# A change to a kernel

A Trainium2 kernel in raw Bass. Each change is traced through the code before it is run; then its result is given, and at the end why.

## The inputs

From the reference program:

~~~python
kernel_name = 'mk_perceiver_d1_seqx_r4_1b7396'
~~~

The reference program's inputs, by name, type and shape:

~~~text
x: float32 [4, 256, 256]
ctx_1024: float32 [4, 4096, 256]
mask_BxS2_bk0: bool [4, 4096]
L0_xattn_g1: float32 [256]
L0_xattn_b1: float32 [256]
L0_xattn_g2: float32 [256]
L0_xattn_b2: float32 [256]
L0_xattn_Wq: float32 [256, 1024]
L0_xattn_Wkv: float32 [256, 2048]
L0_xattn_Wout: float32 [1024, 256]
L0_attn_Qw: float32 [256, 256]
L0_attn_Kw: float32 [256, 256]
L0_attn_Vw: float32 [256, 256]
L0_ffn_wqkv: float32 [2, 256, 1536]
L0_ffn_q_scale: float32 [2, 64]
L0_ffn_k_scale: float32 [2, 64]
L0_ffn_wo: float32 [2, 512, 256]
L0_ffn_ln_g: float32 [2, 256]
L0_ffn_ln_b: float32 [2, 256]
L0_ffn_w1: float32 [2, 256, 1364]
L0_ffn_b1: float32 [2, 1364]
L0_ffn_w2: float32 [2, 682, 256]
L0_ffn_b2: float32 [2, 256]
~~~

## The kernel

This version passes the check below. Parts that the changes do not touch are left out, as marked.

~~~python
from contextlib import ExitStack
import numpy as np
import concourse.bass as bass
from concourse import mybir
F32 = mybir.dt.float32
F32R = mybir.dt.float32r
I32 = mybir.dt.int32
U8 = mybir.dt.uint8
ALU = mybir.AluOpType
ACT = mybir.ActivationFunctionType
X_AXIS = mybir.AxisListType.X
P = 128
BIG = 3.0e38
# ... lines 14 to 17 left out
H, DH = 16, 64
# ... lines 19 to 23 left out
NG = H // 2
GU = 2 * QT
TILES = B * QT
ITEMS = 1 + NCH
PLAN = 2 * ITEMS + 2
# ... lines 29 to 39 left out
def prepare_stage(nc, t, sems, args):
# ... lines 41 to 48 left out
    with nc.Block() as block:
# ... lines 50 to 69 left out
        def _(act):
            act.wait_ge(s["x_var"], 1)
            act.activation(t.x_std[:], t.x_mv[:, :, 1], ACT.Sqrt, bias=t.eps[:]).then_inc(s["x_std"], 1)
            for loaded, raw, (hi, lo) in weights:
                act.wait_ge(s[loaded], 16)
                act.activation(hi[:], raw[:], ACT.Copy).then_inc(s["hi_done"], 1)
# ... lines 76 to 80 left out
        def _(dve):
            dve.memset(t.mask8[:], 1)
# ... lines 83 to 93 left out
            then(dve.tensor_tensor_scan(upto, t.ones[0:B, :], flags, 0.0, ALU.mult, ALU.add))
            then(dve.tensor_scalar(place, flags, -1001.0, 1000.0, ALU.mult, ALU.add))
            then(dve.tensor_tensor(place, place, upto, ALU.add))
# ... lines 97 to 99 left out
            then(dve.tensor_tensor(hits, hits, t.first_key[:].unsqueeze(1).broadcast_to([B, NCH, NCH]), ALU.mult))
            then(dve.tensor_reduce(t.plan_rows[:, 0:NCH], hits, X_AXIS, ALU.add))
# ... lines 102 to 104 left out
            then(dve.tensor_scalar(slots, slots, t.next_slot[:], None, ALU.mult))
            then(dve.tensor_scalar(t.plan_rows[:, 2 * ITEMS:PLAN - 1], upto[:, NCH - 1:NCH], 1.0, None, ALU.add))
# ... lines 107 to 116 left out
            for k in range(TILES):
                dve.tensor_scalar(t.raw[:, 1 + k // QT, k % QT, :], t.x[:, k, :], t.x_mv[:, k, 0:1], t.x_rstd[:, k:k + 1],
                                  ALU.subtract, ALU.mult)
            dve.wait_ge(s["plan_moved"], 16)
            flat = t.plan_flat[:].rearrange("p (b c) -> p b c", b=B)
            for b in range(1, B):
                then(dve.tensor_tensor(flat[:, b, PLAN - 1:PLAN], flat[:, b - 1, PLAN - 1:PLAN],
                                       flat[:, b - 1, PLAN - 2:PLAN - 1], ALU.add))
            dve.tensor_copy(t.plan[:], t.plan_flat[:]).then_inc(s["plan_done"], 1)
            low_parts(dve, 0)
            low_parts(dve, 2)
            dve.wait_ge(s["params_loaded"], 64)
# ... lines 129 to 134 stand in the diff
        "stats_done", "var", "std", "rstd_done", "z_ready", "z_turned", "wide", "x_hi", "x_ready",
        "k_done", "k_hi", "k_ready", "v_done", "v_act", "v_dve",
        "s_done", "s_read", "bias_ready", "alpha_ready", "p_ready", "t_done", "pt_act", "pt_dve",
        "pv_done", "rescaled", "o_added", "dve_step", "pool_step",
        "o_norm", "o_turned", "ot_hi", "ot_lo", "out_done", "x_added")
    s = {n: sems(n) for n in names}
    tokens = args["ctx_1024"].rearrange("b n d -> (b n) d")
    mask_row = args["mask_BxS2_bk0"].rearrange("b (o n) -> o (b n)", o=1)
    wk = [w[:, :, 0:H * DH] for w in t.wkv]
    wv = [w[:, :, H * DH:2 * H * DH] for w in t.wkv]
    q_banks = [t.turn[0], t.turn[1], t.proj]
    k_banks = [t.proj[:], t.s_ps[0][:, 0:2, :].rearrange("p u n -> p (u n)"), t.turn[0][:], t.turn[1][:]]
    v_banks = [t.proj, t.turn[0], t.turn[1], t.proj]
    def counts(eng, b):
        n = eng.value_load(t.plan[0:1, bass.ds(b * PLAN + 2 * ITEMS, 1)], min_val=1, max_val=ITEMS)
        before = eng.value_load(t.plan[0:1, bass.ds(b * PLAN + 2 * ITEMS + 1, 1)], min_val=0, max_val=(B - 1) * ITEMS)
        return n, before
    def value_part(u):
        return t.v[:, u % 2, (u // 2) * 512:(u // 2 + 1) * 512]
    with nc.Block() as block:
        @block.sync
        def _(sp):
            with sp.Fori(0, B) as b:
                count, before = counts(sp, b)
                with sp.Fori(0, count) as i:
                    n = before + i
                    first_key = sp.value_load(t.plan[0:1, bass.ds(b * PLAN + i, 1)], min_val=0, max_val=B * CTX - CH)
                    sp.wait_ge(s["z_ready"], n + 1)
                    sp.dma_start(t.raw[:, 0, :, :], tokens[bass.ds(first_key, CH), :].rearrange("(t p) d -> p t d", p=P)).then_inc(s["raw_loaded"], 16)
                    sp.wait_ge(s["pen_used"], n + 1)
                    sp.dma_start(t.mask8[:, 0, :], mask_row[:, bass.ds(first_key, CH)].partition_broadcast(P)).then_inc(s["pen_loaded"], 16)
        @block.tensor
        def _(pe):
            def queries(b):
                pe.wait_ge(s["x_added"], 2 * b + 2)
                for u in range(4):
                    if u == 3:
                        pe.wait_ge(s["q_ready"], 4 * b + 1)
# ... lines 173 to 179 left out
            def turn_tokens(m):
                pe.wait_ge(s["z_ready"], m + 1)
                for kc in range(KC):
                    for kt in range(KT):
                        last = pe.transpose(t.proj[:, (kc * KT + kt) * P:(kc * KT + kt + 1) * P],
                                            t.z[:, kt, kc * P:(kc + 1) * P], t.ident[:])
                last.then_inc(s["z_turned"], 1)
            def project_keys(m, u):
                if u == 0:
                    pe.wait_ge(s["x_ready"], m + 1)
                if u == 1:
                    pe.wait_ge(s["s_read"], 8 * m + 1)
                for half in range(2):
                    mt = 2 * u + half
                    for kc in range(KC):
                        last = split_product(pe, k_banks[u][:, half * CH:(half + 1) * CH],
                                             [w[:, kc, mt * P:(mt + 1) * P] for w in wk],
                                             [x[:, kc, :] for x in t.xt], kc == 0, kc == KC - 1)
                last.then_inc(s["k_done"], 1)
            def project_values(n, u):
                if u == 0:
                    pe.wait_ge(s["k_ready"], 4 * n + 1)
                if u == 1 or u == 2:
                    pe.wait_ge(s["k_ready"], 4 * n + u + 2)
                if u == 3:
                    pe.wait_ge(s["v_act"], 2 * n + 1)
                for kc in range(KC):
                    last = split_product(pe, v_banks[u][:], [x[:, kc, u % 2 * P:(u % 2 + 1) * P] for x in t.xt],
                                         [w[:, kc, (u // 2) * 512:(u // 2 + 1) * 512] for w in wv], kc == 0, kc == KC - 1)
                last.then_inc(s["v_done"], 1)
            def scores(b, n, g):
                if g == 0:
                    pe.wait_ge(s["k_ready"], 4 * n + 2)
                    pe.wait_ge(s["q_ready"], 4 * b + 1)
# ... lines 214 to 221 left out
            def turn_probs(n, g):
                pe.wait_ge(s["p_ready"], 8 * n + g + 1)
                if g == 0:
                    pe.wait_ge(s["v_act"], 2 * n + 2)
                    pe.wait_ge(s["v_dve"], 2 * n + 1)
# ... lines 227 to 229 left out
                for u in range(GU):
                    for kt in range(KT):
                        last = pe.transpose(t.turn[u // 2][:, ((u % 2) * KT + kt) * P:((u % 2) * KT + kt + 1) * P],
                                            t.probs[g % 3][:, u, kt * P:(kt + 1) * P], t.ident[:])
                last.then_inc(s["t_done"], 1)
            def weighted_values(n, g):
                pe.wait_ge(s["pt_act"], 8 * n + g + 1)
                pe.wait_ge(s["pt_dve"], 8 * n + g + 1)
                pe.wait_ge(s["o_added"], 8 * n + g + NG)
# ... lines 239 to 244 left out
            def output_projection(b):
                pe.wait_ge(s["o_norm"], b + 1)
                for u in range(4):
                    if u >= 2:
                        pe.wait_ge(s["ot_lo"], 4 * b + u - 1)
                    for k in range(2):
                        for qt in range(QT):
                            last = pe.transpose(t.turn[u % 2][:, k * L + qt * P:k * L + (qt + 1) * P],
                                                t.onorm[:, qt, (2 * u + k) * P:(2 * u + k + 1) * P], t.ident[:])
                    last.then_inc(s["o_turned"], 1)
                pe.wait_ge(s["ot_lo"], 4 * b + 4)
                for qt in range(QT):
                    for k in range(8):
# ... lines 258 to 263 stand in the diff
            with pe.Fori(0, B) as b:
                count, before = counts(pe, b)
                pe.wait_ge(s["k_ready"], 4 * before + 1)
                queries(b)
# ... lines 268 to 293 stand in the diff
            def deviations(m):
                act.wait_ge(s["var"], m + 1)
                act.activation(t.std[:], t.mv[:, :, 1], ACT.Sqrt, bias=t.eps[:]).then_inc(s["std"], 1)
            def tokens_hi(m):
                act.wait_ge(s["wide"], m + 1)
                act.activation(t.xt[0][:].rearrange("p k n -> p (k n)"), t.wide[:].rearrange("p k n -> p (k n)"), ACT.Copy
                               ).then_inc(s["x_hi"], 1)
            def keys_hi(m, u):
                act.wait_ge(s["k_done"], 4 * m + u + 1)
                pair = k_banks[u].rearrange("p (m n) -> p m n", m=2)
                heads = t.kp[0:DH, 4 * u:4 * u + 4, :].rearrange("p (m o) n -> p m o n", o=2)
                act.activation(heads[:, :, 0, :], pair[0:DH], ACT.Copy)
                act.activation(heads[:, :, 1, :], pair[DH:P], ACT.Copy).then_inc(s["k_hi"], 1)
            def softmax_part(n, g):
                act.wait_ge(s["bias_ready"], 8 * n + g + 1)
                act.wait_ge(s["rescaled"], 8 * n + g + 1)
                act.activation(t.alpha[:, GU * g:GU * (g + 1)], t.mdiff[:, GU * g:GU * (g + 1)], ACT.Exp,
                               scale=0.125).then_inc(s["alpha_ready"], 1)
                for u in range(GU):
                    at = GU * g + u
                    last = act.activation(t.probs[g % 3][:, u, :], t.s_sb[g % 2][:, u, :], ACT.Exp,
                                          bias=t.mbias[:, at:at + 1], scale=0.125, accum_out=t.rowsum[:, at:at + 1])
                last.then_inc(s["p_ready"], 1)
            def store_turned(n, g):
                act.wait_ge(s["t_done"], 8 * n + g + 1)
                if g >= 3:
# ... lines 320 to 325 stand in the diff
                keys_hi(0, u)
            with act.Fori(0, B) as b:
                count, before = counts(act, b)
                for u in range(4):
                    act.wait_ge(s["q_done"], 4 * b + u + 1)
                    pair = q_banks[u % 3][:].rearrange("p (m n) -> p m n", m=2)
                    for o in range(2):
                        for half in (slice(0, DH), slice(DH, P)):
                            last = act.activation(t.qh[half, 4 * u + o:4 * u + 4:2, :], pair[o * DH:(o + 1) * DH], ACT.Copy)
# ... lines 335 to 360 stand in the diff
                                   ).then_inc(s["ot_hi"], 1)
        @block.gpsimd
        def _(pool):
            with pool.Fori(0, B) as b:
                count, before = counts(pool, b)
                with pool.Fori(0, count) as i:
                    n = pool.snap(before + i)
                    for g in range(NG):
                        cols = slice(GU * g, GU * (g + 1))
                        if g == 0:
                            pool.wait_ge(s["state_zero"], b + 1)
                        pool.wait_ge(s["alpha_ready"], 8 * n + g + 1)
                        pool.wait_ge(s["o_added"], 8 * n + g + 1)
                        pool.tensor_tensor(t.o[:, cols, :], t.o[:, cols, :],
                                           t.alpha[:, cols].unsqueeze(2).broadcast_to([P, GU, DH]), ALU.mult)
                        pool.tensor_tensor(t.den[:, cols], t.den[:, cols], t.alpha[:, cols], ALU.mult).then_inc(s["pool_step"], 1)
                        pool.wait_ge(s["pool_step"], 8 * n + g + 1)
                        pool.wait_ge(s["p_ready"], 8 * n + g + 1)
                        pool.tensor_tensor(t.den[:, cols], t.den[:, cols], t.rowsum[:, cols], ALU.add).then_inc(s["rescaled"], 1)
        @block.vector
        def _(dve):
            dve.memset(t.tick[:], 0.0).then_inc(s["s_read"], 2)
            dve.memset(t.pen[:], 0.0).then_inc(s["o_added"], NG)
            dve.memset(t.mbias[:], 0.0).then_inc(s["rescaled"], NG)
            dve.memset(t.mdiff[:], 0.0).then_inc(s["pen_used"], 1)
            dve.memset(t.mnew[:], 0.0).then_inc(s["x_added"], 2)
            def slot_of(buffer, slot):
                return buffer[:, bass.ds(slot, 1)].rearrange("p o k n -> p (o k) n")
            def statistics(m, slot):
                for k in range(KT):
                    last = dve.bn_stats(t.stats[:, k, :], slot_of(t.raw, slot)[:, k, :])
                last.then_inc(s["stats_done"], 1)
            def variances(m):
                dve.wait_ge(s["stats_done"], m + 1)
                dve.memset(t.tick[:, 1:2], 0.0)
                for k in range(KT):
                    last = dve.bn_aggr(t.mv[:, k, :], t.stats[:, k, :])
                last.then_inc(s["var"], 1)
            def inverse_deviations(m):
                dve.wait_ge(s["std"], m + 1)
                dve.reciprocal(t.rstd[:], t.std[:]).then_inc(s["rstd_done"], 1)
            def normalised(m, slot):
                dve.wait_ge(s["rstd_done"], m + 1)
                for k in range(KT):
                    last = dve.tensor_scalar(t.z[:, k, :], slot_of(t.raw, slot)[:, k, :], t.mv[:, k, 0:1], t.rstd[:, k:k + 1],
                                             ALU.subtract, ALU.mult)
                last.then_inc(s["z_ready"], 1)
            def gained(m, slot):
                dve.wait_ge(s["z_turned"], m + 1)
                gain = t.gains[:, bass.ds(slot, 1), :].rearrange("p o n -> p (o n)")
                for kc in range(KC):
                    last = dve.tensor_scalar(t.wide[:, kc, :], t.proj[:, kc * CH:(kc + 1) * CH], gain[:, kc:kc + 1],
                                             gain[:, KC + kc:KC + kc + 1], ALU.mult, ALU.add)
                last.then_inc(s["wide"], 1)
            def tokens_lo(m):
                dve.wait_ge(s["x_hi"], m + 1)
                dve.tensor_tensor(t.xt[1][:], t.wide[:], t.xt[0][:].bitcast(F32), ALU.subtract).then_inc(s["x_ready"], 1)
            def keys_lo(m, u):
                dve.wait_ge(s["k_hi"], 4 * m + u + 1)
                pair = k_banks[u].rearrange("p (m n) -> p m n", m=2)
                hi = t.kp[0:DH, 4 * u:4 * u + 4, :].rearrange("p (m o) n -> p m o n", o=2).bitcast(F32)
# ... lines 422 to 427 stand in the diff
            normalised(0, 1)
            gained(0, 1)
            tokens_lo(0)
            for u in range(2):
                keys_lo(0, u)
            with dve.Fori(0, B) as b:
                count, before = counts(dve, b)
                dve.memset(t.mstate[:], -BIG)
                dve.memset(t.den[:], 0.0)
                dve.memset(t.o[:], 0.0).then_inc(s["state_zero"], 1)
                for u in range(4):
                    dve.wait_ge(s["q_hi"], 4 * b + u + 1)
                    pair = q_banks[u % 3][:].rearrange("p (m n) -> p m n", m=2)
                    for o in range(2):
                        for half in (slice(0, DH), slice(DH, P)):
                            last = dve.tensor_tensor(t.ql[half, 4 * u + o:4 * u + 4:2, :], pair[o * DH:(o + 1) * DH],
                                                     t.qh[half, 4 * u + o:4 * u + 4:2, :].bitcast(F32), ALU.subtract)
                    last.then_inc(s["q_ready"], 1)
                with dve.Fori(0, count) as i:
                    n = dve.snap(before + i)
                    slot = dve.value_load(t.plan[0:1, bass.ds(b * PLAN + ITEMS + i, 1)], min_val=0, max_val=B)
                    for g in range(NG + 5):
                        if g >= 5:
                            cols = slice(GU * (g - 5), GU * (g - 4))
# ... lines 452 to 463 stand in the diff
                            if g >= 2:
                                dve.wait_ge(s["p_ready"], 8 * n + g - 1)
                            dve.memset(t.tick[:, 0:1], 0.0)
                            for u in range(GU):
                                at = GU * g + u
                                last = dve.tensor_tensor_reduce(
                                    out=t.s_sb[g % 2][:, u, :], in0=t.s_ps[g % 2][:, u, :], in1=t.pen[:], scale=1.0,
                                    scalar=t.mstate[:, at:at + 1], op0=ALU.add, op1=ALU.max, accum_out=t.mnew[:, at:at + 1])
                            last.then_inc(s["s_read"], 1)
                            dve.wait_ge(s["s_read"], 8 * n + g + 3)
                            dve.tensor_tensor(t.mdiff[:, cols], t.mstate[:, cols], t.mnew[:, cols], ALU.subtract)
# ... lines 475 to 507 stand in the diff
                dve.wait_ge(s["dve_step"], b + 1)
                dve.tensor_tensor(t.onorm[:].rearrange("p q (h d) -> p h q d", h=H),
                                  t.o[:].rearrange("p (h q) d -> p h q d", q=QT),
                                  t.inv[:].rearrange("p (h q) -> p h q", q=QT).unsqueeze(3).broadcast_to([P, H, QT, DH]),
                                  ALU.mult).then_inc(s["o_norm"], 1)
                for u in range(4):
                    dve.wait_ge(s["ot_hi"], 4 * b + u + 1)
                    out, hi = (o[:, 2 * u:2 * u + 2, :].rearrange("p k n -> p (k n)") for o in (t.ot[1], t.ot[0]))
                    dve.tensor_tensor(out, t.turn[u % 2][:], hi.bitcast(F32), ALU.subtract).then_inc(s["ot_lo"], 1)
                for qt in range(QT):
                    dve.wait_ge(s["out_done"], 2 * b + qt + 1)
                    x = t.x[:, bass.ds(b * QT + qt, 1), :].rearrange("p o n -> p (o n)")
                    dve.tensor_tensor(x, x, t.s_ps[qt][:, 0, :], ALU.add).then_inc(s["x_added"], 1)
def split_blocks(w, k, cols):
    return [part[:, k, cols] for part in w]
def attend_stage(nc, t, sems, args):
    s = {n: sems(n) for n in (
        "w_loaded", "w_hi", "w_ready", "mask_loaded", "step", "var", "std", "z_ready", "turned", "xt_hi", "xt_ready",
        "qk_done", "qk_hi", "qk_ready", "v_done", "v_act", "v_dve", "s_done", "s_read", "bias_ready", "p_ready",
        "t_done", "pt_ready", "pv_done", "x_done")}
    with nc.Block() as block:
# ... lines 529 to 534 left out
        def _(pe):
# ... lines 536 to 552 left out
            for pair in range(4):
# ... lines 554 to 559 left out
                last.then_inc(s["v_done"], 1)
# ... lines 561 to 568 left out
            for b in range(B):
                pe.wait_ge(s["p_ready"], b + 1)
                pe.wait_ge(s["v_act"], 2)
                pe.wait_ge(s["v_dve"], 2)
# ... lines 573 to 582 left out
        def _(act):
            act.wait_ge(s["var"], 1)
            act.activation(t.std[:], t.mv[:, :, 1], ACT.Sqrt, bias=t.eps[:]).then_inc(s["std"], 1)
            for k in range(3):
                act.wait_ge(s["w_loaded"], 48)
                act.activation(t.w[k][0][:], t.w_raw[k][:], ACT.Copy).then_inc(s["w_hi"], 1)
            for a in range(4):
                half, kc = a // 2, a % 2
                act.wait_ge(s["turned"], a + 1)
                act.activation(t.xt[0][:, kc, half * 512:half * 512 + 512], t.bank[a][:], ACT.Copy).then_inc(s["xt_hi"], 1)
            for c in range(8):
                half, which, mt = c // 4, c % 4 // 2, c % 2
                act.wait_ge(s["qk_done"], c + 1)
                act.activation((t.qt, t.kt)[which][0][:, mt, half * 512:half * 512 + 512], t.bank[(4 + c) % 8][:], ACT.Copy
                               ).then_inc(s["qk_hi"], 1)
            for pair in (0, 2):
                act.wait_ge(s["v_done"], pair + 1)
                act.activation(t.v[:, 2 * pair:2 * pair + 2, :].rearrange("p k n -> p (k n)"), t.bank[4 + pair][:], ACT.Copy
                               ).then_inc(s["v_act"], 1)
# ... lines 602 to 609 left out
        def _(dve):
# ... lines 611 to 615 left out
            for k in range(TILES):
                last = dve.bn_stats(t.stats[:, k, :], t.x[:, k, :])
            then(last)
            for k in range(TILES):
                last = dve.bn_aggr(t.mv[:, k, :], t.stats[:, k, :])
            last.then_inc(s["var"], 1)
            dve.wait_ge(s["std"], 1)
            then(dve.reciprocal(t.rstd[:], t.std[:]))
            for k in range(TILES):
                dve.tensor_scalar(t.z[:, k, :], t.x[:, k, :], t.mv[:, k, 0:1], t.rstd[:, k:k + 1], ALU.subtract, ALU.mult
# ... lines 626 to 639 left out
            for pair in (1, 3):
                dve.wait_ge(s["v_done"], pair + 1)
                dve.tensor_copy(t.v[:, 2 * pair:2 * pair + 2, :].rearrange("p k n -> p (k n)"), t.bank[4 + pair][:]
                                ).then_inc(s["v_dve"], 1)
            dve.wait_ge(s["mask_loaded"], 16)
            for b in range(B):
                dve.wait_ge(s["s_done"], b + 1)
                for qt in range(QT):
                    at = 2 * b + qt
                    last = dve.tensor_tensor_reduce(
                        out=t.s_sb[:, at, :], in0=t.bank[b][:, qt * L:(qt + 1) * L], in1=t.causal[:, qt, :], scale=1.0,
                        scalar=-BIG, op0=ALU.add, op1=ALU.max, accum_out=t.mx[:, at:at + 1])
                then(last)
                dve.tensor_scalar(t.bias[:, 2 * b:2 * b + 2], t.mx[:, 2 * b:2 * b + 2], -1.0 / 16.0, None, ALU.mult
# ... lines 654 to 658 left out
            for b in range(B):
                dve.wait_ge(s["pv_done"], b + 1)
                for qt in range(QT):
                    at = 2 * b + qt
                    last = dve.scalar_tensor_tensor(out=t.x[:, at, :], in0=t.bank[b][:, qt * D:(qt + 1) * D],
                                                    scalar=t.inv[:, at:at + 1], in1=t.x[:, at, :], op0=ALU.mult, op1=ALU.add)
# ... lines 665 to 681 left out
def transformer_stage(nc, t, sems, args, out):
    names = (
# ... lines 684 to 687 left out
        "o_turned", "o_hi", "o_ready", "e_done", "e_added", "half_stats", "stats_shifted", "var", "std", "mv_ready",
# ... lines 689 to 697 left out
    with nc.Block() as block:
        @block.sync
        def _(sp):
# ... lines 701 to 706 left out
            with sp.Fori(0, DEPTH) as l:
                def layer(name):
                    return args[f"L0_ffn_{name}"][bass.ds(l, 1)]
# ... lines 710 to 730 left out
                stats = t.stats[:].rearrange("p (b q) n -> p b q n", q=2)
                load(t.stats[1:P, :, 6:12], t.tail_stats[0:P - 1, :, :], "stats_shifted")
                load(stats[0:1, :, 1, 6:12], tails[P - 1:P, :, 0, :], "stats_shifted")
# ... lines 734 to 751 left out
        def _(pool):
            pool.memset(t.tick[:], 0.0)
# ... lines 754 to 758 left out
            def split(parts, raw, loads, base):
                hi, lo = parts
                pool.wait_ge(s["stage_loaded"], loads)
                pool.tensor_tensor(t.tick[:, 1:2], t.tick[:, 0:1], t.tick[:, 0:1], ALU.add)
# ... lines 763 to 770 left out
            with pool.Fori(0, DEPTH) as l:
                def cosines(i):
# ... lines 773 to 775 left out
                    for w in range(2):
                        last = pool.tensor_tensor(
                            t.cos_part[:, w, :, :], t.qk_sb[i % 2][:, w, :].rearrange("p (h d) -> p h d", h=LH),
                            t.cos[:, i % 2, w, :].unsqueeze(1).broadcast_to([P, LH, LDH]), ALU.mult)
# ... lines 780 to 782 left out
                for q in range(QT):
                    pool.tensor_tensor(t.cos[:, q], t.rot_cos[:, q], t.scales[:], ALU.mult)
                    for a, b in ((0, 32), (32, 0)):
                        last = pool.tensor_tensor(t.sin[:, q, :, a:a + 32], t.rot_sin[:, q, :, a:a + 32],
                                                  t.scales[:, :, b:b + 32], ALU.mult)
# ... lines 788 to 799 left out
                pool.tensor_tensor(t.y[:], t.y[:], t.b2[:].unsqueeze(1).broadcast_to([P, TILES, D]), ALU.add).then_inc(s["b2_added"], 1)
# ... lines 801 to 923 left out
        def _(act):
            act.wait_ge(s["first_var"], 1)
            act.activation(t.std[:], t.mv[:, :, 1], ACT.Sqrt, bias=t.eps[:]).then_inc(s["first_std"], 1)
            act.wait_ge(s["stage_loaded"], 16)
            act.activation(t.wqkv[0][:].rearrange("p k n -> p (k n)"), t.staging[:], ACT.Copy).then_inc(s["first_hi"], 1)
            with act.Fori(0, DEPTH) as l:
                def store_tile(i, w):
# ... lines 931 to 936 left out
                    act.activation(dst, t.bank[w][:], ACT.Copy).then_inc(s["qkv_copied"], 1)
# ... lines 938 to 946 left out
                def store_heads(i):
                    q = slice((i % 2) * P, (i % 2 + 1) * P)
                    for c in range(3):
                        act.wait_ge(s["c_done"], 24 * l + 3 * i + c + 1)
                        bank = t.bank[3 + c][:].rearrange("p (k n) -> p k n", k=4)
                        if c < 2:
                            act.activation(t.qh[:, 4 * c:4 * c + 4, q], bank, ACT.Copy).then_inc(s["c_hi"], 1)
                        else:
                            act.activation(t.kp[0:LDH, 0:LH:2, q], bank[0:LDH], ACT.Copy)
                            act.activation(t.kp[0:LDH, 1:LH:2, q], bank[LDH:P], ACT.Copy).then_inc(s["c_hi"], 1)
                def attend(b, j):
                    n = 32 * l + 8 * b
                    if j < LH + 2:
# ... lines 960 to 966 left out
                        if j >= 2 and j % 2:
# ... lines 968 to 971 left out
                            act.activation(t.pt[h % 2][:].rearrange("p k q -> p (k q)"), t.bank[3][:, 0:3 * P], ACT.Copy
                                           ).then_inc(s["pt_act"], 1)
                def store_output(b):
                    for q in range(QT):
                        act.wait_ge(s["o_turned"], 8 * l + 2 * b + q + 1)
                        act.activation(t.ot[0][:, q, :, :].rearrange("p k n -> p (k n)"), t.bank[(6, 3)[q]][:], ACT.Copy).then_inc(s["o_hi"], 1)
                for a in range(4):
                    half, kc = a // 2, a % 2
                    act.wait_ge(s["turned"], 8 * l + a + 1)
                    act.activation(t.xt[0][:, kc, 2 * half:2 * half + 2, kc:kc + L], halves(t.bank[a]), ACT.Copy).then_inc(s["xt_hi"], 1)
                for step in ACT_ORDER:
                    {"B": store_tile, "N": find_norms, "C": store_heads, "D": attend, "E": store_output}[step[0]](*step[1:])
                act.wait_ge(s["var"], l + 1)
                act.activation(t.std[:], t.mv[:, :, 1], ACT.Sqrt, bias=t.eps[:]).then_inc(s["std"], 1)
                for a in range(4):
                    half, kc = a // 2, a % 2
                    act.wait_ge(s["wide_ready"], 4 * l + a + 1)
                    act.activation(t.xt[0][:, kc, 2 * half:2 * half + 2, 0:L + kc], t.wide[:, kc, 2 * half:2 * half + 2, 0:L + kc],
                                   ACT.Copy).then_inc(s["xt_hi"], 1)
# ... lines 991 to 996 left out
                def hidden_hi(k):
# ... lines 998 to 1000 left out
                    act.activation(t.u[0][:, k % 6, :], t.hidden[k % 2][:], ACT.Copy).then_inc(s["u_hi"], 1)
# ... lines 1002 to 1007 left out
        def _(dve):
# ... lines 1009 to 1015 left out
            at_first(dve.memset(t.stats[:], 0.0))
            for k in (6, 9):
                last = dve.memset(t.stats[0:1, 0:TILES:2, k:k + 1], 64.0)
# ... lines 1019 to 1026 left out
            at_first(dve.reciprocal(t.rstd[:], t.std[:]))
            for k in range(TILES):
                dve.tensor_scalar(t.y[:, k, :], t.x[:, k, :], t.mv[:, k, 0:1], t.rstd[:, k:k + 1], ALU.subtract, ALU.mult
# ... lines 1030 to 1033 left out
            with dve.Fori(0, DEPTH) as l:
# ... lines 1035 to 1041 left out
                def rotate_tile(i, part):
                    if part == 3:
                        sine_part(i)
                    elif part == 4:
                        add_parts(i)
                def sine_part(i):
# ... lines 1048 to 1053 left out
                    for a, b in ((0, 32), (32, 0)):
                        for w in range(2):
                            last = dve.tensor_tensor(t.sin_part[:, w, :, a:a + 32], qk[:, w, :, b:b + 32],
                                                     t.sin[:, i % 2, w, a:a + 32].unsqueeze(1).broadcast_to([P, LH, 32]), ALU.mult)
                    last.then_inc(s["sin_part"], 1)
                def add_parts(i):
                    dve.wait_ge(s["sin_part"], 8 * l + i + 1)
                    dve.wait_ge(s["squared"], 8 * l + i + 1)
                    dve.tensor_reduce(t.sums[:, i % 2], t.squares[:].rearrange("p w (h d) -> p (w h) d", h=LH), X_AXIS, ALU.add
# ... lines 1063 to 1067 left out
                    dve.tensor_tensor(t.rot_q[i % 2][:], t.cos_part[:, 0].unsqueeze(2).broadcast_to([P, LH, 2, LDH]),
                                      t.sin_part[:, 0].unsqueeze(2).broadcast_to([P, LH, 2, LDH]), ALU.add)
                    k_view = t.rot_k[i % 2][:].rearrange("p (h d) -> p h d", h=LH)
                    dve.tensor_tensor(k_view, t.cos_part[:, 1], t.sin_part[:, 1], ALU.add).then_inc(s["summed"], 1)
                def divide_norms(i):
# ... lines 1073 to 1077 left out
                    dve.tensor_scalar(t.q_norm[:, i, :], t.inverses[:, 0:LH], 8.0, None, ALU.mult)
                    dve.tensor_tensor(k_view, k_view, t.inverses[:, LH:2 * LH].unsqueeze(2).broadcast_to([P, LH, LDH]), ALU.mult
# ... lines 1080 to 1092 left out
                def normalise(b, half):
# ... lines 1094 to 1096 left out
                    for q in range(QT):
                        last = dve.tensor_tensor(t.o[:, q, half * L:(half + 1) * L].rearrange("p (h d) -> p h d", h=4), o[:, q],
                                                 t.inv[:, :, q].unsqueeze(2).broadcast_to([P, 4, LDH]), ALU.mult)
                    last.then_inc(s["o_half"], 1)
                def attend(b, j):
                    n = 32 * l + 8 * b
                    if j < LH + 2:
                        if j == 7:
                            normalise(b, 0)
                        if j < LH:
# ... lines 1107 to 1110 left out
                            for q, cols, _ in keys_of(j):
                                last = dve.tensor_tensor_reduce(
                                    out=t.p[j % 4][:, cols], in0=t.bank[4 + j % 2][:, cols], in1=t.window[:, cols], scale=1.0,
                                    scalar=-BIG, op0=ALU.add, op1=ALU.max, accum_out=t.mx[:, j, q:q + 1])
                            last.then_inc(s["s_read"], 1)
                            dve.wait_ge(s["s_read"], n + j + 1)
                            dve.scalar_tensor_tensor(out=t.bias[:, j, :], in0=t.mx[:, j, :], scalar=-1.0,
                                                     in1=t.q_norm[:, 2 * b:2 * b + 2, j], op0=ALU.mult, op1=ALU.mult
# ... lines 1119 to 1128 left out
                def store_output(b):
# ... lines 1130 to 1133 left out
                    for q in range(QT):
                        dve.wait_ge(s["e_done"], 8 * l + 2 * b + q + 1)
                        dve.tensor_tensor(t.y[:, 2 * b + q, :], t.y[:, 2 * b + q, :], t.bank[7 - q][:, 0:D], ALU.add
                                          ).then_inc(s["e_added"], 1)
                    dve.wait_ge(s["e_added"], 8 * l + 2 * b + 2)
                    for k in (2 * b, 2 * b + 1):
                        dve.bn_stats(t.stats[:, k, 0:6], t.y[:, k, 0:P])
# ... lines 1141 to 1155 left out
                for k in range(TILES):
                    last = dve.bn_aggr(t.mv[:, k, :], t.stats[:, k, :])
                last.then_inc(s["var"], 1)
                dve.wait_ge(s["std"], l + 1)
                dve.reciprocal(t.mv[:, :, 1], t.std[:]).then_inc(s["mv_ready"], 1)
                dve.wait_ge(s["mv_ready"], l + 1)
                dve.scalar_tensor_tensor(out=t.edge[:], in0=t.mv[0:1, 0:TILES:2, 0], scalar=-1.0, in1=t.mv[0:1, 0:TILES:2, 1],
                                         op0=ALU.mult, op1=ALU.mult).then_inc(s["edge_row"], 1)
                for k in range(TILES):
                    dve.tensor_scalar(t.z[:, k, 0:P], t.y[:, k, 0:P], t.mv[:, k, 0:1], t.mv[:, k, 1:2], ALU.subtract, ALU.mult)
                dve.wait_ge(s["mv_shifted"], 32 * l + 32)
                for k in range(TILES):
                    last = dve.tensor_scalar(t.z[:, k, P:D], t.y[:, k, P:D], t.mv_up[:, k, 0:1], t.mv_up[:, k, 1:2], ALU.subtract, ALU.mult)
# ... lines 1169 to 1171 left out
                dve.tensor_scalar(t.wide[:, 1, :, 0], t.bank[4][:, 0:B], t.ln[:, 0, 1:2], t.ln[:, 1, 1:2], ALU.mult, ALU.add)
                for a in range(4):
                    half, kc = a // 2, a % 2
                    dve.wait_ge(s["turned"], 8 * l + 4 + a + 1)
                    dve.tensor_scalar(t.wide[:, kc, 2 * half:2 * half + 2, kc:kc + L], halves(t.bank[a]), t.ln[:, 0, kc:kc + 1],
                                      t.ln[:, 1, kc:kc + 1], ALU.mult, ALU.add).then_inc(s["wide_ready"], 1)
                for a in range(4):
                    half, kc = a // 2, a % 2
                    dve.wait_ge(s["xt_hi"], 8 * l + 4 + a + 1)
                    lo, hi, full = (x[:, kc, 2 * half:2 * half + 2, 0:L + kc] for x in (t.xt[1], t.xt[0], t.wide))
                    low_part(lo, full, hi).then_inc(s["xt_ready"], 1)
                def gate(k):
# ... lines 1184 to 1187 left out
                    dve.scalar_tensor_tensor(out=t.hidden[k % 2][:], in0=t.pairs[k % 3][1][:], scalar=t.b1[:, 0, k % 6:k % 6 + 1],
                                             in1=t.gelu[k % 2][:], op0=ALU.add, op1=ALU.mult).then_inc(s["gated"], 1)
# ... lines 1190 to 1192 left out
                def add_down(half):
                    if half == 0:
                        dve.wait_ge(s["b2_added"], l + 1)
                    for k in range(4):
                        tile = 4 * half + k
                        dve.wait_ge(s["down_done"], 8 * l + tile + 1)
                        dve.tensor_tensor(t.y[:, tile, :], t.y[:, tile, :], t.bank[(4, 7)[tile % 2]][:, 0:D], ALU.add
# ... lines 1200 to 1210 left out
            dve.tensor_tensor(t.x[:], t.x[:], t.y[:], ALU.add).then_inc(s["result"], 1)
def latent_stages(nc, t, whole, sem_maker, args, out, stages):
    with ExitStack() as ctx:
        def sb(name, shape, dt=F32):
            return ctx.enter_context(nc.sbuf_tensor(f"a_{name}", shape, dt))
# ... lines 1216 to 1223 left out
        t.stats, t.mv = sb("stats", [P, TILES, 6]), sb("mv", [P, TILES, 2])
        t.std, t.rstd, t.mx, t.bias, t.rowsum, t.inv = (sb(n, [P, TILES]) for n in ("std", "rstd", "mx", "bias", "rowsum", "inv"))
# ... lines 1226 to 1236 left out
    with ExitStack() as ctx:
        def sb(name, shape, dt=F32):
            return ctx.enter_context(nc.sbuf_tensor(f"f_{name}", shape, dt))
# ... lines 1240 to 1254 left out
        t.wide = work[:, 2048:2048 + 2 * B * (L + 2)].rearrange("p (k b n) -> p k b n", k=KC, b=B)
# ... lines 1256 to 1268 left out
        t.stats, t.tail_stats, t.mv, t.mv_up = sb("stats", [P, TILES, 12]), sb("tail_stats", [P, TILES, 6]), sb("mv", [P, TILES, 2]), sb("mv_up", [P, TILES, 2])
        t.std, t.rstd = sb("std", [P, TILES]), sb("rstd", [P, TILES])
# ... lines 1271 to 1276 left out
        t.tick, t.tick_dve = sb("tick", [P, 2]), sb("tick_dve", [P, 1])
# ... lines 1278 to 1280 left out
def program(nc, args, out, stages=3):
    with ExitStack() as whole:
# ... lines 1283 to 1285 left out
        def sem_maker(ctx, prefix):
            return lambda name: ctx.enter_context(nc.semaphore(f"{prefix}_{name}"))
# ... lines 1288 to 1290 left out
        with ExitStack() as ctx:
            def sb(name, shape, dt=F32):
                return ctx.enter_context(nc.sbuf_tensor(name, shape, dt))
# ... lines 1294 to 1297 left out
            t.raw, t.mask8 = sb("raw", [P, 1 + B, KT, D]), sb("mask8", [P, 1 + B, CH], U8)
            t.plan = sb("plan", [1, B * PLAN], I32)
            with ExitStack() as inner:
                def raw(name, shape, dt=F32):
                    return inner.enter_context(nc.sbuf_tensor(name, shape, dt))
# ... lines 1303 to 1317 left out
            t.wide = sb("wide", [P, KC, CH])
            t.xt = parts("xt", [P, KC, CH])
            t.pen = sb("pen", [P, CH])
            t.tick, t.tick_pool = sb("tick", [P, 3]), sb("tick_pool", [P, 2])
            t.stats, t.mv, t.std, t.rstd = sb("stats", [P, 2, 6]), sb("mv", [P, 2, 2]), sb("std", [P, 2]), sb("rstd", [P, 2])
# ... lines 1323 to 1333 left out
            t.turn = [ctx.enter_context(nc.psum_tensor(f"turn{k}", [P, 512], F32)) for k in range(2)]
            t.proj = ctx.enter_context(nc.psum_tensor("proj", [P, 512], F32))
# ... lines 1336 to 1347 left out
def constants():
# ... lines 1349 to 1352 left out
    seen = np.where(j <= i, 0.0, -BIG).astype(np.float32)
# ... lines 1354 to 1384 left out
~~~

## The check

Each version is built for the chip and then run in the instruction-level simulator with its race detector on. The run must end, and the outputs must be finite and agree with the reference within bounds. A version can fail by a data race, a semaphore race, a deadlock, NaN or inf, wrong values, a read of memory that it has not written, or a refusal by the build. The simulator fills memory that was never written with NaN and refuses most reads of bytes that still belong to an earlier tile.

## Change 1, to the kernel above

~~~diff
--- before.py
+++ after.py
@@ -129,6 +129,10 @@
             for slot in range(1 + B):
                 last = dve.tensor_copy(t.gains[:, slot, :], t.norm[:, 0 if slot == 0 else 1, :])
             then(last)
+PE_BETWEEN = {(1, 1): ["K2", "K3"], (2, 1): ["V0", "V1", "V2"], (3, 1): ["V3"], (5, 0): ["turn"], (7, 2): ["K0"], (8, 2): ["K1"]}
+ACT_BETWEEN = {(0, 1): ["K2", "K3"], (1, 1): ["V0"], (2, 0): ["V2"], (3, 0): ["std"], (6, 0): ["x"], (8, 2): ["K0"], (9, 2): ["K1"]}
+DVE_BETWEEN = {(1, 0): ["stats"], (1, 1): ["var", "K2", "K3"], (2, 1): ["V1"], (3, 1): ["V3"], (4, 0): ["rstd"], (4, 1): ["z"],
+               (5, 2): ["wide"], (6, 2): ["x"], (9, 2): ["K0"], (10, 2): ["pen", "K1"]}
 def cross_stage(nc, t, sems, args):
     names = (
         "raw_loaded", "pen_loaded", "pen_used", "q_done", "q_hi", "q_ready", "state_zero",
@@ -258,6 +262,17 @@
                         last = split_product(pe, t.s_ps[qt][:, 0, :], [o[:, k, qt * P:(qt + 1) * P] for o in t.ot],
                                              [w[:, k, :] for w in t.wout], k == 0, k == 7)
                     last.then_inc(s["out_done"], 1)
+            def prepare(b, n, what):
+                if what == "turn":
+                    pe.wait_ge(s["v_dve"], 2 * n + 2)
+                    turn_tokens(n + 1)
+                elif what[0] == "V":
+                    project_values(n, int(what[1]))
+                elif what in ("K0", "K1"):
+                    project_keys(n + 1, int(what[1]))
+                else:
+                    pe.wait_ge(s["q_ready"], 4 * b + 4)
+                    project_keys(n, int(what[1]))
             turn_tokens(0)
             for u in range(2):
                 project_keys(0, u)
@@ -268,26 +283,18 @@
                 with pe.Fori(0, count) as i:
                     n = pe.snap(before + i)
                     for j in range(NG + 4):
-                        if j == 5:
-                            pe.wait_ge(s["v_dve"], 2 * n + 2)
-                            turn_tokens(n + 1)
+                        for what in PE_BETWEEN.get((j, 0), ()):
+                            prepare(b, n, what)
                         if j < NG:
                             scores(b, n, j)
-                        if j == 1:
-                            pe.wait_ge(s["q_ready"], 4 * b + 4)
-                            for u in (2, 3):
-                                project_keys(n, u)
-                        if j == 2:
-                            for u in range(3):
-                                project_values(n, u)
-                        if j == 3:
-                            project_values(n, 3)
+                        for what in PE_BETWEEN.get((j, 1), ()):
+                            prepare(b, n, what)
                         if j >= 4:
                             weighted_values(n, j - 4)
                         if 2 <= j < NG + 2:
                             turn_probs(n, j - 2)
-                        if j == 7 or j == 8:
-                            project_keys(n + 1, j - 7)
+                        for what in PE_BETWEEN.get((j, 2), ()):
+                            prepare(b, n, what)
                 output_projection(b)
         @block.scalar
         def _(act):
@@ -320,6 +327,18 @@
                     act.wait_ge(s["pv_done"], 8 * n + g - 2)
                 act.activation(t.pt[g % 3][:, 0:2, :, :].rearrange("p u k q -> p (u k q)"), t.turn[0][:], ACT.Copy
                                ).then_inc(s["pt_act"], 1)
+            def prepare(n, what):
+                if what == "std":
+                    deviations(n + 1)
+                elif what == "x":
+                    tokens_hi(n + 1)
+                elif what[0] == "V":
+                    u = int(what[1])
+                    act.wait_ge(s["v_done"], 4 * n + u + 1)
+                    act.activation(value_part(u), v_banks[u][:], ACT.Copy).then_inc(s["v_act"], 1)
+                else:
+                    u = int(what[1])
+                    keys_hi(n + 1 if u < 2 else n, u)
             deviations(0)
             tokens_hi(0)
             for u in range(2):
@@ -335,26 +354,17 @@
                     last.then_inc(s["q_hi"], 1)
                 with act.Fori(0, count) as i:
                     n = act.snap(before + i)
-                    for g in range(NG + 2):
-                        if g == 2:
-                            act.wait_ge(s["v_done"], 4 * n + 3)
-                            act.activation(value_part(2), v_banks[2][:], ACT.Copy).then_inc(s["v_act"], 1)
-                        if g == 3:
-                            deviations(n + 1)
-                        if g == 6:
-                            tokens_hi(n + 1)
+                    for g in range(NG + 3):
+                        for what in ACT_BETWEEN.get((g, 0), ()):
+                            prepare(n, what)
                         if g < NG:
                             softmax_part(n, g)
-                        if g == 0:
-                            for u in (2, 3):
-                                keys_hi(n, u)
-                        if g == 1:
-                            act.wait_ge(s["v_done"], 4 * n + 1)
-                            act.activation(value_part(0), v_banks[0][:], ACT.Copy).then_inc(s["v_act"], 1)
-                        if g >= 2:
+                        for what in ACT_BETWEEN.get((g, 1), ()):
+                            prepare(n, what)
+                        if 2 <= g < NG + 2:
                             store_turned(n, g - 2)
-                        if g >= 8:
-                            keys_hi(n + 1, g - 8)
+                        for what in ACT_BETWEEN.get((g, 2), ()):
+                            prepare(n, what)
                 for u in range(4):
                     act.wait_ge(s["o_turned"], 4 * b + u + 1)
                     act.activation(t.ot[0][:, 2 * u:2 * u + 2, :].rearrange("p k n -> p (k n)"), t.turn[u % 2][:], ACT.Copy
@@ -422,6 +432,32 @@
                 lo = t.kp[DH:P, 4 * u:4 * u + 4, :].rearrange("p (m o) n -> p m o n", o=2)
                 dve.tensor_tensor(lo[:, :, 0, :], pair[0:DH], hi[:, :, 0, :], ALU.subtract)
                 dve.tensor_tensor(lo[:, :, 1, :], pair[DH:P], hi[:, :, 1, :], ALU.subtract).then_inc(s["k_ready"], 1)
+            def prepare(n, slot, what):
+                if what == "stats":
+                    dve.wait_ge(s["raw_loaded"], 16 * n + 16)
+                    dve.memset(t.tick[:, 2:3], 0.0)
+                    statistics(n + 1, slot)
+                elif what == "var":
+                    variances(n + 1)
+                elif what == "rstd":
+                    inverse_deviations(n + 1)
+                elif what == "z":
+                    normalised(n + 1, slot)
+                elif what == "wide":
+                    gained(n + 1, slot)
+                elif what == "x":
+                    tokens_lo(n + 1)
+                elif what == "pen":
+                    dve.wait_ge(s["pen_loaded"], 16 * n + 16)
+                    dve.tensor_scalar(t.pen[:], t.mask8[:, bass.ds(slot, 1), :].rearrange("p o n -> p (o n)"), -1.0, BIG,
+                                      ALU.add, ALU.mult).then_inc(s["pen_used"], 1)
+                elif what[0] == "V":
+                    u = int(what[1])
+                    dve.wait_ge(s["v_done"], 4 * n + u + 1)
+                    dve.tensor_copy(value_part(u), v_banks[u][:]).then_inc(s["v_dve"], 1)
+                else:
+                    u = int(what[1])
+                    keys_lo(n + 1 if u < 2 else n, u)
             statistics(0, 1)
             variances(0)
             inverse_deviations(0)
@@ -452,12 +488,8 @@
                             dve.wait_ge(s["pv_done"], 8 * n + g - 4)
                             dve.wait_ge(s["rescaled"], 8 * n + g - 4 + NG)
                             dve.tensor_tensor(t.o[:, cols, :], t.o[:, cols, :], t.pv_ps[:], ALU.add).then_inc(s["o_added"], 1)
-                        if g == 1:
-                            dve.wait_ge(s["raw_loaded"], 16 * n + 16)
-                            dve.memset(t.tick[:, 2:3], 0.0)
-                            statistics(n + 1, slot)
-                        if g == 4:
-                            inverse_deviations(n + 1)
+                        for what in DVE_BETWEEN.get((g, 0), ()):
+                            prepare(n, slot, what)
                         if g < NG:
                             cols = slice(GU * g, GU * (g + 1))
                             dve.wait_ge(s["s_done"], 8 * n + g + 1)
@@ -475,33 +507,16 @@
                             dve.tensor_scalar(t.mbias[:, cols], t.mnew[:, cols], -0.125, None, ALU.mult).then_inc(s["bias_ready"], 1)
                             dve.wait_ge(s["bias_ready"], 8 * n + g + 1)
                             dve.tensor_copy(t.mstate[:, cols], t.mnew[:, cols])
-                        if g == 1:
-                            variances(n + 1)
-                        if g == 4:
-                            normalised(n + 1, slot)
-                        if g == 1:
-                            for u in (2, 3):
-                                keys_lo(n, u)
-                        if g == 2 or g == 3:
-                            u = 2 * g - 3
-                            dve.wait_ge(s["v_done"], 4 * n + u + 1)
-                            dve.tensor_copy(value_part(u), v_banks[u][:]).then_inc(s["v_dve"], 1)
+                        for what in DVE_BETWEEN.get((g, 1), ()):
+                            prepare(n, slot, what)
                         if 2 <= g < NG + 2:
                             dve.wait_ge(s["t_done"], 8 * n + g - 1)
                             if g - 2 >= 3:
                                 dve.wait_ge(s["pv_done"], 8 * n + g - 4)
                             dve.tensor_copy(t.pt[(g - 2) % 3][:, 2:4, :, :].rearrange("p u k q -> p (u k q)"), t.turn[1][:]
                                             ).then_inc(s["pt_dve"], 1)
-                        if g == 5:
-                            gained(n + 1, slot)
-                        if g == 6:
-                            tokens_lo(n + 1)
-                        if g == 10:
-                            dve.wait_ge(s["pen_loaded"], 16 * n + 16)
-                            dve.tensor_scalar(t.pen[:], t.mask8[:, bass.ds(slot, 1), :].rearrange("p o n -> p (o n)"), -1.0, BIG,
-                                              ALU.add, ALU.mult).then_inc(s["pen_used"], 1)
-                        if g == 9 or g == 10:
-                            keys_lo(n + 1, g - 9)
+                        for what in DVE_BETWEEN.get((g, 2), ()):
+                            prepare(n, slot, what)
                 dve.wait_ge(s["o_added"], 8 * (before + count) + NG)
                 dve.wait_ge(s["rescaled"], 8 * (before + count) + NG)
                 dve.reciprocal(t.inv[:], t.den[:]).then_inc(s["dve_step"], 1)
~~~

### Trace

1. The hunks, in diff order.
   - Module level: three tables appear, `PE_BETWEEN`, `ACT_BETWEEN` and `DVE_BETWEEN`, keyed by (trip, position).
   - PE: a nested `prepare(b, n, what)`. It touches `proj`, `turn[0]`, `turn[1]`, `s_ps[0]`, and waits on `v_dve`, `q_ready` plus those inside the helpers.
   - PE loop: literal `if j == ...` blocks become table lookups at positions 0, 1 and 2.
   - ACT: a nested `prepare(n, what)` (`std`, `xt[0]`, `v`, `kp`; `v_done`, `v_act`).
   - ACT loop: lookups, range `NG + 2` becomes `NG + 3`, and `store_turned` gets an upper bound.
   - DVE: a nested `prepare(n, slot, what)` (`stats`, `mv`, `rstd`, `z`, `wide`, `xt[1]`, `pen`, `v`, `kp`, `tick`).
   - DVE loop: lookups at positions 0, 1 and 2.

2. PE order by hand. `NG = H // 2 = 8`, so j runs 0..11.
   - Before: j=5 turn ahead of scores; j=1 after scores K2, K3; j=2 V0, V1, V2; j=3 V3; j=7 and j=8 after `turn_probs`, keys 0 and 1 of n+1.
   - Table: (5,0) turn, (1,1) K2 K3, (2,1) V0 V1 V2, (3,1) V3, (7,2) K0, (8,2) K1.
   Position 0 stands ahead of `scores`, 1 between `scores` and `weighted_values`, 2 after `turn_probs`. At j=5 the turn still precedes scores(5). Every key lies below 12, so none goes unused. The sequence is the old one, item for item.

3. Does the string dispatch send each item to the right helper on PE? "turn" is tested by equality, `what[0] == "V"` is upper case, "K0"/"K1" call `project_keys(n + 1, ...)`, and the `else` gets only K2 and K3 with `project_keys(n, ...)`. The wait `pe.wait_ge(s["q_ready"], 4 * b + 4)` is now issued twice. `q_ready` only rises, four times per b, all from the DVE loop that precedes its inner `Fori`. The second wait is met as soon as it is reached; it clears nothing, and changes no count.

4. ACT order. Before, g ran 0..9: V2 at 2, std at 3 and x at 6, all ahead of softmax; K2 K3 at 0 and V0 at 1 after softmax; `store_turned` for g=2..9; keys of n+1 at g=8 and 9 at the end.
   - Table: (2,0) V2, (3,0) std, (6,0) x, (0,1) K2 K3, (1,1) V0, (8,2) K0, (9,2) K1. These agree.
   - The added trip is g=10: no table key, `g < NG` false, `2 <= 10 < 10` false. It emits nothing.
   Could `store_turned(n, 8)` slip in, waiting on a ninth `t_done` of the item? The bound `g < NG + 2` stops it at g-2 = 7.

5. ACT helper arguments. `keys_hi(n + 1 if u < 2 else n, u)`: K2, K3 use n, K0, K1 use n+1. V0 gives `value_part(0)`, `v_banks[0]` = `proj`, wait `v_done` 4n+1. V2 gives `turn[1]`, wait 4n+3. Both match the removed literals, and `v_act` rises twice an item.

6. DVE order. g runs 0..12. Before: the o addition, then stats at 1 or rstd at 4; scores reads; then at 1 variances, keys 2, 3; at 4 normalised; V1 at 2 and V3 at 3 (`u = 2 * g - 3`); the `pt` copy; then wide at 5, x at 6, K0 at 9, and at 10 pen before K1.
   - Table: (1,0) stats; (1,1) var, K2, K3; (2,1) V1; (3,1) V3; (4,0) rstd; (4,1) z; (5,2) wide; (6,2) x; (9,2) K0; (10,2) pen, K1.
   "var" is lower case and tested before `what[0] == "V"`, so it does not reach `int("a")`. "pen" precedes "K1" in its list, as before. `cols` is not touched by `prepare`, so the slice for g stays intact.

7. Waits of the removed DVE blocks: `raw_loaded` 16n+16 with the `tick[:, 2:3]` memset before `statistics`; `pen_loaded` 16n+16; `v_done` 4n+u+1. All three reappear in `prepare`. `slot` is passed as an argument and is the `value_load` of the same trip.

8. The handshake at n=0, for the PSUM banks. PE j=1 writes keys 2 into `turn[0]` and keys 3 into `turn[1]`, so `k_done` reaches 3 and 4. ACT at g=0 waits for these, and `k_hi` goes to 3 and 4; DVE at g=1 then subtracts, and `k_ready` goes to 3 and 4.
   - V0 into `proj` waits `k_ready` 1. V1 into `turn[0]` waits 4n+u+2 = 3, V2 into `turn[1]` waits 4. So both banks have been read by ACT and DVE before they are overwritten.
   - V3 into `proj` waits `v_act` 1, ACT's copy of V0.
   - The token turn at j=5 writes `proj` after `v_dve` 2, which is DVE's copy of V3.
   The PSUM page of the Trainium skill warns that two engines in one bank at once collide; each of these pairs has a completion wait between it.

9. The preparation chain at n=0. DVE g=1 gives `var` 2; ACT g=3 makes `std` 2; DVE g=4 makes `rstd_done` 2 and `z_ready` 2. PE j=5 turns the tokens, DVE g=5 makes `wide` 2, ACT g=6 makes `x_hi` 2, DVE g=6 makes `x_ready` 2, and PE j=7 starts keys 0 of item 1.
   Can it lock? ACT at g=6 has done softmax(5) and `store_turned(3)`, whose `t_done` 4 comes from PE j=5. DVE g=5 needs only scores(5) and the turn, both at PE j=5. DVE g=6 needs scores(6), which PE issues at j=6 ahead of the j=7 wait. No cycle appears.

10. Keys 1 at j=8 go into `s_ps[0]` and wait `s_read` 8m+1 = 9 for m=1. `s_read` starts at 2 and rises once per group, so 9 means groups 0..6 are read; group 6 is the last in `s_ps[0]`. Group 7 sits in `s_ps[1]`. That closes it.
   A middle item, n=3, shifts every threshold by its own per-item count (4, 8, 2 or 16). On the last item the n+1 work still runs on all three engines, as each table is applied unconditionally.

11. `pen` is rewritten at g=10, after its last read at g=7 on the same engine. Groups 8 and 9 have several DVE instructions and semaphore waits in between, and the next read is at g=0 of the next item, gated by `s_done` and following K1's waits.

12. Names: each `prepare` is local to its engine's function and defined after the helpers it calls; `value_part` and `v_banks` belong to `cross_stage`. The tables are module-level, and no printed name collides. No buffer, operand or shape is new, so space does not change. Lines 214 to 244 and similar left-out parts are not altered.

13. Weighing: each engine's instruction stream comes out in the same order with the same operands and counts, apart from one redundant `q_ready` wait. The riskiest place was the extra ACT trip, closed by `if 2 <= g < NG + 2`. The forecast is that the check is met.

Verdict before the run: it passes the check (chance of passing: 96 in 100).

### Result

The version passed the check.

## Why change 1 passed

A near version deadlocked:

~~~text
DeadlockException: Deadlock detected!
simulate(): machine quiescent with 8 timeline(s) still parked — deadlock:
  Core 0: PE waits for ACT, ACT waits for PE.
  The program has branches, so an instruction said to be still to come may never run.
  Core 0: PE is stuck at I-469 (RegisterAlu, just before kernel.py:236): cross_v_act (Sem136) is 0 and must be >= 2. ACT I-988 (Activation, kernel.py:336) would add 1, but ACT is stuck at it; 1 more instruction would add to it.
[cut]
~~~

From that version to this one (the hunks that bear on the fault; 2 others are left out):

~~~diff
--- before.py
+++ after.py
@@ -288,9 +288,11 @@
                         if j < NG:
                             scores(b, n, j)
+                        for what in PE_BETWEEN.get((j, 1), ()):
+                            prepare(b, n, what)
                         if j >= 4:
                             weighted_values(n, j - 4)
                         if 2 <= j < NG + 2:
                             turn_probs(n, j - 2)
-                        for what in PE_BETWEEN.get((j, 1), ()):
+                        for what in PE_BETWEEN.get((j, 2), ()):
                             prepare(b, n, what)
                 output_projection(b)
@@ -504,4 +508,6 @@
                             dve.wait_ge(s["bias_ready"], 8 * n + g + 1)
                             dve.tensor_copy(t.mstate[:, cols], t.mnew[:, cols])
+                        for what in DVE_BETWEEN.get((g, 1), ()):
+                            prepare(n, slot, what)
                         if 2 <= g < NG + 2:
                             dve.wait_ge(s["t_done"], 8 * n + g - 1)
@@ -510,5 +516,5 @@
                             dve.tensor_copy(t.pt[(g - 2) % 3][:, 2:4, :, :].rearrange("p u k q -> p (u k q)"), t.turn[1][:]
                                             ).then_inc(s["pt_dve"], 1)
-                        for what in DVE_BETWEEN.get((g, 1), ()):
+                        for what in DVE_BETWEEN.get((g, 2), ()):
                             prepare(n, slot, what)
                 dve.wait_ge(s["o_added"], 8 * (before + count) + NG)
~~~

The rule comes from the code. At j=2 `turn_probs(n, 0)` waits `pe.wait_ge(s["v_act"], 2 * n + 2)` and `v_dve` 2n+1. Those counts come from ACT's copies of V0 and V2 and DVE's copy of V1, which need PE's `project_values`. So PE must issue V0, V1 and V2 before that wait. Here the position-1 lookup stands ahead of `turn_probs`, so `(2, 1): ["V0", "V1", "V2"]` comes first, as the removed `if j == 2` block did.

The near version ran the position-1 lookup after `turn_probs`. PE reached the wait for `cross_v_act` 2 with V0 unissued. ACT at g=1 was held at V0's copy, waiting for `v_done` 1. The message shows this: value 0, needed 2; ACT is stuck at the activation that would add 1, and one more would add to it (V2, by the code).

DVE had a second cycle: V1's copy stood after `dve.wait_ge(s["t_done"], 8 * n + g - 1)`, while `turn_probs` needs `v_dve` 1 before adding to `t_done`. The printed part of the message does not name it, and it was not run alone. Position 1 ahead of the `pt` copy removes it.

On a chip. No chip run of this version is shown, and a pass in the simulator leaves that open.

The trace in hindsight. The forecast was right. Step 2 decided it by placing position 1 ahead of `turn_probs`, "item for item"; step 6 did the same for DVE. The trace never tested the `v_act` and `v_dve` waits of `turn_probs` directly.
Step 9 is false in "DVE g=5 needs only scores(5) and the turn": at n=0 it also waits for `pv_done` 1, `rescaled` 9, `p_ready` 4 and `t_done` 4.
Step 10 is false in "every threshold by its own per-item count (4, 8, 2 or 16)": `wide`, `x_hi` and `z_ready` rise by 1 per item.
The pass settles the lock doubt of step 9 in the simulator.

To carry over. When literal per-trip blocks become table lookups at fixed positions, check for each position that the work producing a semaphore count is issued ahead of the same engine's wait that depends, through another engine, on that work.
